# Final expert's last token chunk: output columns computed, accumulated and stored in two halves, on two PSUM banks and two DMA queues

A Trainium2 kernel in raw Bass, reviewed for correctness before it was run.

## The reference

~~~python
import numpy as np
import jax
import jax.numpy as jnp
def _softmax(x, axis=-1):
    return jax.nn.softmax(x, axis=axis)
def _gelu(x):
    return jax.nn.gelu(x, approximate=True)
def _silu(x):
    return jax.nn.silu(x)
def _sigmoid(x):
    return jax.nn.sigmoid(x)
def _layernorm(x, axis=-1, eps=1e-05):
    m = jnp.mean(x, axis=axis, keepdims=True)
    v = jnp.var(x, axis=axis, keepdims=True)
    return (x - m) / jnp.sqrt(v + eps)
def _scatter_add(tgt, idx, src, axis=0):
    return tgt.at[idx].add(src)
def _segment_sum(src, seg, n):
    return jax.ops.segment_sum(src, seg, n)
kernel_name = 'mk_decoder_preln_d1_seqx_r8_ec0aa5'
def setup_inputs(seed: int=0):
    np.random.seed(seed)
    _w = jnp.asarray
    def _rec_inputs():
        import jax
        import jax.numpy as jnp
        _rk = jax.random.key(seed)
        x = -0.000125 + 0.9999 * jax.random.normal(jax.random.fold_in(_rk, 1), (2, 256, 256), jnp.float32)
        _lenS = 256 - jax.random.randint(jax.random.fold_in(_rk, 7), (2,), 0, max(1, 256 // 4) + 1, jnp.int32)
        _lenS2 = 512 - jax.random.randint(jax.random.fold_in(_rk, 8), (2,), 0, max(1, 512 // 4) + 1, jnp.int32)
        _ctx_2048P = jax.random.normal(jax.random.fold_in(_rk, 11), (2, 16, 256), jnp.float32)
        _ctx_2048c = jax.random.dirichlet(jax.random.fold_in(_rk, 511), 0.3 * jnp.ones((16,), jnp.float32), (2, 512))
        _ctx_2048t = jnp.einsum('bsk,bkd->bsd', _ctx_2048c, _ctx_2048P)
        _ctx_2048t = _ctx_2048t * jax.lax.rsqrt(jnp.mean(jnp.square(_ctx_2048t)) + 1e-12) * 0.953939
        ctx_2048 = -0.000514642 + 1.00011 * (_ctx_2048t + 0.3 * jax.random.normal(jax.random.fold_in(_rk, 611), (2, 512, 256), jnp.float32))
        _validS = jnp.arange(256)[None, :] < _lenS[:, None]
        _validS2 = jnp.arange(512)[None, :] < _lenS2[:, None]
        _causal = jnp.tril(jnp.ones((256, 256), dtype=bool))
        mask_BxS2_bk0 = jnp.logical_not(jnp.broadcast_to(_validS2[:, :], (2, 512)))
        return (x, ctx_2048, mask_BxS2_bk0)
    x, ctx_2048, mask_BxS2_bk0 = _rec_inputs()
    def _L0_attn_setup():
        import jax, jax.numpy as jnp
        import numpy as np
        N_HEADS = 16
        key = jax.random.key(seed)
        ks = jax.random.split(key, 9)
        B, S, D = (2, 256, 256)
        s = 0.02
        return {'X': jax.random.normal(ks[0], (B, S, D), jnp.float32), 'Wq': jax.random.normal(ks[1], (D, D), jnp.float32) * s, 'bq': jax.random.normal(ks[2], (D,), jnp.float32) * s, 'Wk': jax.random.normal(ks[3], (D, D), jnp.float32) * s, 'bk': jax.random.normal(ks[4], (D,), jnp.float32) * s, 'Wv': jax.random.normal(ks[5], (D, D), jnp.float32) * s, 'bv': jax.random.normal(ks[6], (D,), jnp.float32) * s, 'Wo': jax.random.normal(ks[7], (D, D), jnp.float32) * s, 'bo': jax.random.normal(ks[8], (D,), jnp.float32) * s}
    _L0_attn_all = _L0_attn_setup()
    _L0_attn_in = {k: v for k, v in _L0_attn_all.items() if k in ('Wq', 'bq', 'Wk', 'bk', 'Wv', 'bv', 'Wo', 'bo')}
    del _L0_attn_all
    def _L0_xattn_setup():
        import jax, jax.numpy as jnp
        import numpy as np
        key = jax.random.key(seed)
        k1, k2, k3 = jax.random.split(key, 3)
        B, S, D, M = (8, 256, 256, 128)
        hidden_states = jax.random.normal(k1, (B, S, D), dtype=jnp.float32)
        memory_tokens = jax.random.normal(k2, (B, M, D), dtype=jnp.float32)
        memory_mask = jax.random.randint(k3, (B, M), 0, 2).astype(jnp.bool_)
        return {'hidden_states': hidden_states, 'memory_tokens': memory_tokens, 'memory_mask': memory_mask}
    _L0_xattn_all = _L0_xattn_setup()
    _L0_xattn_in = {k: v for k, v in _L0_xattn_all.items() if k in ()}
    del _L0_xattn_all
    def _L0_ffn_setup():
        import jax, jax.numpy as jnp
        import numpy as np
        ALPHA = 1.702
        LIMIT = 7.0
        TOP_K = 4
        B, S, H = (1, 128, 256)
        E, D = (16, 256)
        key = jax.random.key(seed)
        ks = jax.random.split(key, 7)
        s = 0.02
        return {'hidden_states': jax.random.normal(ks[0], (B, S, H), dtype=jnp.float32), 'router_weight': jax.random.normal(ks[1], (E, H), dtype=jnp.float32) * s, 'router_bias': jax.random.normal(ks[2], (E,), dtype=jnp.float32) * s, 'gate_up_proj': jax.random.normal(ks[3], (E, H, 2 * D), dtype=jnp.float32) * s, 'gate_up_proj_bias': jax.random.normal(ks[4], (E, 2 * D), dtype=jnp.float32) * s, 'down_proj': jax.random.normal(ks[5], (E, D, H), dtype=jnp.float32) * s, 'down_proj_bias': jax.random.normal(ks[6], (E, H), dtype=jnp.float32) * s}
    _L0_ffn_all = _L0_ffn_setup()
    _L0_ffn_in = {k: v for k, v in _L0_ffn_all.items() if k in ('router_weight', 'router_bias', 'gate_up_proj', 'gate_up_proj_bias', 'down_proj', 'down_proj_bias')}
    del _L0_ffn_all
    return {'x': x, 'ctx_2048': ctx_2048, 'mask_BxS2_bk0': mask_BxS2_bk0, 'L0_attn_Wq': _L0_attn_in['Wq'], 'L0_attn_bq': _L0_attn_in['bq'], 'L0_attn_Wk': _L0_attn_in['Wk'], 'L0_attn_bk': _L0_attn_in['bk'], 'L0_attn_Wv': _L0_attn_in['Wv'], 'L0_attn_bv': _L0_attn_in['bv'], 'L0_attn_Wo': _L0_attn_in['Wo'], 'L0_attn_bo': _L0_attn_in['bo'], 'L0_ffn_router_weight': _L0_ffn_in['router_weight'], 'L0_ffn_router_bias': _L0_ffn_in['router_bias'], 'L0_ffn_gate_up_proj': _L0_ffn_in['gate_up_proj'], 'L0_ffn_gate_up_proj_bias': _L0_ffn_in['gate_up_proj_bias'], 'L0_ffn_down_proj': _L0_ffn_in['down_proj'], 'L0_ffn_down_proj_bias': _L0_ffn_in['down_proj_bias']}
def reference(x, ctx_2048, mask_BxS2_bk0, L0_attn_Wq, L0_attn_bq, L0_attn_Wk, L0_attn_bk, L0_attn_Wv, L0_attn_bv, L0_attn_Wo, L0_attn_bo, L0_ffn_router_weight, L0_ffn_router_bias, L0_ffn_gate_up_proj, L0_ffn_gate_up_proj_bias, L0_ffn_down_proj, L0_ffn_down_proj_bias):
    import jax
    import jax.numpy as jnp
    def _L0_attn_ref(X, Wq, bq, Wk, bk, Wv, bv, Wo, bo):
        import jax, jax.numpy as jnp
        import numpy as np
        N_HEADS = 16
        B, S, D = X.shape
        H = N_HEADS
        d_head = D // H
        scale = jnp.asarray(1.0 / np.sqrt(np.sqrt(d_head)), X.dtype)
        Q = (X @ Wq.T + bq).reshape(B, S, H, d_head) * scale
        K = (X @ Wk.T + bk).reshape(B, S, H, d_head) * scale
        V = (X @ Wv.T + bv).reshape(B, S, H, d_head)
        scores = jnp.einsum('bqhd,bkhd->bhqk', Q, K)
        causal = jnp.tril(jnp.ones((S, S), bool))
        scores = jnp.where(causal[None, None], scores, -jnp.inf)
        attn = jax.nn.softmax(scores.astype(jnp.float32), axis=-1).astype(X.dtype)
        out = jnp.einsum('bhqk,bkhd->bqhd', attn, V).reshape(B, S, D)
        return out @ Wo.T + bo
    def _L0_xattn_ref(hidden_states, memory_tokens, memory_mask):
        import jax, jax.numpy as jnp
        import numpy as np
        B, S, D = hidden_states.shape
        scale = 1.0 / jnp.sqrt(jnp.asarray(D, hidden_states.dtype))
        scores = jnp.einsum('bsd,bmd->bsm', hidden_states, memory_tokens) * scale
        neg_inf = jnp.asarray(-1e+30, scores.dtype)
        scores = jnp.where(memory_mask[:, None, :], scores, neg_inf)
        attn = jax.nn.softmax(scores, axis=-1)
        readout = jnp.einsum('bsm,bmd->bsd', attn, memory_tokens)
        valid_b = jnp.any(memory_mask, axis=-1)
        out = jnp.where(valid_b[:, None, None], readout, jnp.zeros_like(readout))
        return out
    def _L0_ffn_ref(hidden_states, router_weight, router_bias, gate_up_proj, gate_up_proj_bias, down_proj, down_proj_bias):
        import jax, jax.numpy as jnp
        import numpy as np
        ALPHA = 1.702
        LIMIT = 7.0
        TOP_K = 4
        B, S, H = (1, 128, 256)
        E, D = (16, 256)
        batch, seq, hdim = hidden_states.shape
        x = hidden_states.reshape(-1, hdim)
        T = x.shape[0]
        logits = x @ router_weight.T + router_bias
        top_val, top_idx = jax.lax.top_k(logits, TOP_K)
        top_val = jax.nn.softmax(top_val, axis=-1)
        router_scores = jnp.zeros_like(logits).at[jnp.arange(T)[:, None], top_idx].set(top_val)
        gate_up = jnp.einsum('th,ehd->etd', x, gate_up_proj) + gate_up_proj_bias[:, None, :]
        gate = gate_up[..., ::2]
        up = gate_up[..., 1::2]
        gate = jnp.minimum(gate, LIMIT)
        up = jnp.clip(up, -LIMIT, LIMIT)
        glu = gate * jax.nn.sigmoid(gate * ALPHA)
        out = jnp.einsum('etd,edh->eth', (up + 1.0) * glu, down_proj) + down_proj_bias[:, None, :]
        out = out * router_scores.T[:, :, None]
        out = out.sum(axis=0)
        return out.reshape(batch, seq, hdim)
    x = x + _L0_attn_ref(_layernorm(x, axis=-1), L0_attn_Wq, L0_attn_bq, L0_attn_Wk, L0_attn_bk, L0_attn_Wv, L0_attn_bv, L0_attn_Wo, L0_attn_bo)
    x = x + _L0_xattn_ref(_layernorm(x, axis=-1), ctx_2048, mask_BxS2_bk0)
    x = x + _L0_ffn_ref(_layernorm(x, axis=-1), L0_ffn_router_weight, L0_ffn_router_bias, L0_ffn_gate_up_proj, L0_ffn_gate_up_proj_bias, L0_ffn_down_proj, L0_ffn_down_proj_bias)
    return x
_drawn_inputs = setup_inputs
def setup_inputs(seed=0):
    import zlib
    import numpy as np
    out = dict(_drawn_inputs(seed))
    spreads = {}
    factors = {'L0_attn_Wq': 8.0,
     'L0_attn_bq': 8.0,
     'L0_attn_Wk': 8.0,
     'L0_attn_bk': 64.0,
     'L0_attn_Wv': 3.89,
     'L0_attn_bv': 8.0,
     'L0_attn_Wo': 3.657,
     'L0_attn_bo': 3.177,
     'L0_ffn_router_bias': 8.0,
     'L0_ffn_gate_up_proj_bias': 43.906,
     'L0_ffn_down_proj_bias': 6.436,
     'L0_ffn_gate_up_proj': 3.075,
     'L0_ffn_down_proj': 2.695}
    for name, (base, spread) in spreads.items():
        noise = np.random.default_rng([zlib.crc32(name.encode()), seed]).standard_normal(out[name].shape)
        drawn = base * np.exp(spread * noise) if base else spread * noise
        out[name] = jnp.asarray(drawn.astype(out[name].dtype))
    for name, factor in factors.items():
        out[name] = (out[name] * factor).astype(out[name].dtype)
    return out
~~~

## The kernel before

This version passed the check below.

Parts that the change does not touch are left out, as marked.

~~~python
import math
from contextlib import ExitStack
import concourse.bass as bass
from concourse import mybir
F32 = mybir.dt.float32
F32R = mybir.dt.float32r
BF16 = mybir.dt.bfloat16
U8 = mybir.dt.uint8
ALU = mybir.AluOpType
ACT = mybir.ActivationFunctionType
AX = mybir.AxisListType
P = 128
B, S, D = 2, 256, 256
M = 512
H, DH = 16, 16
E, F = 16, 256
TOP_K = 4
T = B * S
NC = T // P
QC = S // P
KD = D // P
KM = M // P
HG = 4
NG = H // HG
G8 = P // DH
BLK = 3
HP = 32
EPS = 1e-5
ALPHA, LIMIT = 1.702, 7.0
GLU_MAX = LIMIT / (1.0 + math.exp(-ALPHA * LIMIT))
NEG = -1e30
HUGE = 3e38
GU = 2 * F * KD
DW = D * KD
ROWS3 = 2 * 32 + E
def decoder_layer(nc, x_d, ctx_d, ctxT_d, wqkv_d, wo_d, params_d, rows_d, mask_d, dbias_d, we_d, out_d):
    ctx = ExitStack()
    with ctx:
        def sb(name, shape, dt=F32):
            return ctx.enter_context(nc.sbuf_tensor(name, shape, dt))
        def sem(name):
            return ctx.enter_context(nc.semaphore(name))
        PS = ctx.enter_context(nc.psum_tensor("PS", [P, 8, 512], F32))
        first_use = ExitStack()
        x = first_use.enter_context(nc.sbuf_tensor("x", [P, NC, D], F32))
        ctxT = first_use.enter_context(nc.sbuf_tensor("ctxT", [P, B * KD, M], F32))
        wqkv = first_use.enter_context(nc.sbuf_tensor("wqkv", [P, 3, KD, D], F32))
# ... lines 48 to 121 left out
        erec = sb("erec", [P, NC])
        score = sb("score", [P, NC, E])
        score3 = sb("score3", [P, NC, ROWS3])
        scoreT = sb("scoreT", [ROWS3, T], F32R)
        XH = sb("XH", [P, KD, T], F32R)
        XL = sb("XL", [P, KD, T], F32R)
# ... lines 128 to 131 left out
        HH = [sb(f"HH{i}", [P, KD, T], F32R) for i in range(2)]
        HL = [sb(f"HL{i}", [P, KD, T], F32R) for i in range(2)]
# ... lines 134 to 141 left out
        cth, ctl = [keys_high0[:, :, :], keys_high1[:, :, :]], [keys_low[:, b * KD:(b + 1) * KD, :] for b in range(B)]
        glu, upc, hid = (pt_flat[:, i * KD * T:(i + 1) * KD * T].rearrange("p (m t) -> p m t", m=KD) for i in range(3))
        acc = x3
        qkv_in = [sem(f"w{n}_in") for n in "qkv"]
        x_in = [sem(f"x_in{c}") for c in range(NC)]
# ... lines 147 to 166 left out
        router_high, router_low = sem("router_high"), sem("router_low")
        cth_done, ctl_done = sem("cth_done"), sem("ctl_done")
        yh_done, yl_done = sem("yh_done"), sem("yl_done")
        xs_done, xbias_done, xexp_done, xpT_done = sem("xs_done"), sem("xbias_done"), sem("xexp_done"), sem("xpT_done")
        xpt_done, xav_done, x3_done = sem("xpt_done"), sem("xav_done"), sem("x3_done")
        xh_done, xl_done = sem("xh_done"), sem("xl_done")
        kh_done, kl_done, qh_done, ql_done = (sem(n) for n in ("kh_done", "kl_done", "qh_done", "ql_done"))
        logit_ps, dlog_done, elog_done, score_done = sem("logit_ps"), sem("dlog_done"), sem("elog_done"), sem("score_done")
        scoreT_ps, scoreT_done, dbias_ps = sem("scoreT_ps"), sem("scoreT_done"), sem("dbias_ps")
        whg_done, wlg_done, whd_done, wld_done = sem("whg_done"), sem("wlg_done"), sem("whd_done"), sem("wld_done")
        gu_done, glu_done, up_done, upc_done = (sem(n) for n in ("gu_done", "glu_done", "up_done", "upc_done"))
        hid_done, hh_done, hl_done, y_done, acc_done = (
            sem(n) for n in ("hid_done", "hh_done", "hl_done", "y_done", "acc_done"))
        out_done = sem("out_done")
        dbias_zero, dbias_split, score3_zero, score_parts = (sem(n) for n in ("dbias_zero", "dbias_split", "score3_zero", "score_parts"))
        XS_BANK, XT_BANK, XV_BANK = (7, 2, 4, 5), (3, 4, 6, 3), (1, 2, 4, 5)
        NV = 2 * B * NG
        Q_BANK = (2, 7)
        TAIL = 2 * NG + 3
        block = ctx.enter_context(nc.Block())
        def wait(eng, s, value):
            if not isinstance(value, int) or value > 0:
                eng.wait_ge(s, value)
        LAST = E - 1
        LAST_BANK = (6, 6, 7, 0)
        PARTS = [(b, m) for b in range(B) for m in range(KD)]
        def all_experts(eng, body, last):
            for e in (0, 1):
                body(e, e, 0)
            with eng.Fori(1, E // 2 - 1) as pair:
                for slot in (0, 1):
                    body(pair * 2 + slot, slot, pair)
            body(LAST - 1, 0, LAST // 2)
            last()
        xv = x_d.rearrange("b (c p) d -> p (b c) d", p=P)
        ov = out_d.rearrange("b (c p) d -> p (b c) d", p=P)
        @block.sync
        def _(sp):
            for c in (0, 2):
                sp.dma_start(x[:, c, :], xv[:, c, :]).then_inc(x_in[c], 16)
            for j in (1, 0, 2):
                sp.dma_start(wqkv[:, j], wqkv_d[:, j]).then_inc(qkv_in[j], 16)
            sp.dma_start(rows[:, :], rows_d.rearrange("(a n) -> a n", a=1).to_broadcast([P, 2 * D + E])).then_inc(row_in, 16)
            for e in range(2):
                sp.dma_start(raw_g[e][:, :], we_d[e, :, 0:GU]).then_inc(raw_g_in[e], 16)
                sp.dma_start(raw_w[e][:, :], we_d[e, :, GU:]).then_inc(raw_w_in[e], 16)
            sp.dma_start(wo[:, :, :], wo_d).then_inc(wo_in, 16)
            sp.dma_start(mask8[:, :], mask_d.rearrange("(a n) -> a n", a=1).to_broadcast([P, B * M])).then_inc(mask_in, 16)
            sp.dma_start(ctxT[:, :, :], ctxT_d).then_inc(ctxT_in, 16)
            sp.dma_start(ctx_sb[:, :, :], ctx_d.rearrange("b (c p) d -> p (b c) d", p=P)).then_inc(ctx_in, 16)
            sp.wait_ge(dbias_zero, 1)
            for block in range(3):
                sp.dma_start(dbias[block * 32:block * 32 + E, :], dbias_d).then_inc(dbias_in, 16)
            with sp.Fori(1, E // 2) as pair:
                for slot in (0, 1):
                    sp.wait_ge(wlg_done, pair * 2 + slot - 1)
                    expert = we_d[bass.ts(pair * 2 + slot, 1)].rearrange("e p n -> p (e n)")
                    sp.dma_start(raw_g[slot][:, :], expert[:, 0:GU]).then_inc(raw_g_in[slot], 16)
                    sp.wait_ge(wld_done, pair * 2 + slot - 1)
                    sp.dma_start(raw_w[slot][:, :], expert[:, GU:]).then_inc(raw_w_in[slot], 16)
            for c in range(NC):
                sp.wait_ge(acc_done, NC * E + c + 1)
                sp.dma_start(ov[:, c, :], acc[:, c, :]).then_inc(out_done, 16)
            sp.wait_ge(out_done, 16 * NC)
        @block.gpsimd
        def _(pool):
            step = [0]
            def link(ins):
                step[0] += 1
                ins.then_inc(const_step, 1)
                pool.wait_ge(const_step, step[0])
            g = nc.gpsimd
            g.memset(warm[:, :], 0.0).then_inc(warm_done, 1)
            g.memset(half[:, :], -0.5)
            g.memset(eps[:, :], EPS).then_inc(eps_done, 1)
            link(g.memset(ident[:, :], 0.0))
            g.affine_select(out=ident[:, :], in_=ident[:, :], compare_op=ALU.not_equal, fill=1.0, base=0,
                            pattern=[[-1, P]], channel_multiplier=1).then_inc(ident_done, 1)
            link(g.memset(headmask[:, :], -DH ** -0.25))
            link(g.affine_select(out=headmask[:, :], in_=headmask[:, :], compare_op=ALU.is_ge, fill=0.0, base=0,
                                 pattern=[[-DH, G8]], channel_multiplier=1))
            g.affine_select(out=headmask[:, :], in_=headmask[:, :], compare_op=ALU.is_ge, fill=0.0, base=DH - 1,
                            pattern=[[DH, G8]], channel_multiplier=-1).then_inc(mask_done, 1)
            link(g.memset(causal[:, :], 0.0))
            for cols in (slice(0, P), slice(2 * P, BLK * P)):
                g.affine_select(out=causal[:, cols], in_=causal[:, cols], compare_op=ALU.is_ge, fill=-NEG, base=0,
                                pattern=[[-1, P]], channel_multiplier=1).then_inc(causal_done, 1)
            g.memset(ones_f[:, :], 1.0)
# ... lines 255 to 259 left out
            def rstds(n):
                chunks = slice((n - 1) % B * QC, (n - 1) % B * QC + QC)
                pool.wait_ge(stat_done, n + 2)
                g.tensor_tensor(rstd[:, chunks], ve[:, chunks], half[:, chunks], ALU.pow).then_inc(rstd_done, 1)
            def add_output_bias():
                pool.wait_ge(row_in, 16)
                for c in range(NC):
                    pool.wait_ge(x_in[c], 16)
                    i = g.tensor_tensor(xb[:, c, :], x[:, c, :], bo_b, ALU.add)
                i.then_inc(xb_done, 1)
            def low_projection(j):
# ... lines 271 to 284 left out
            def low_down(e, slot):
                wait(pool, whd_done, e + 1)
                wait(pool, y_done, (e - 1) * 2)
                g.tensor_tensor(WLd[slot][:, :, :].rearrange("p k d -> p (k d)"), raw_w[slot][:, :],
                                WHd[slot][:, :, :].rearrange("p k d -> p (k d)").bitcast(F32), ALU.subtract
# ... lines 290 to 293 left out
            def masks():
# ... lines 295 to 301 left out
                for b in range(B):
                    g.tensor_scalar(pen[:, b * M:(b + 1) * M], pen[:, b * M:(b + 1) * M], valid[:, b:b + 1], -NEG,
                                    ALU.subtract, ALU.mult).then_inc(pen_done, 1)
            def split_router():
                pool.wait_ge(param_in, 16)
# ... lines 307 to 339 left out
            pool.wait_ge(dbias_split, 1)
            g.tensor_scalar(dbias_high[:, :], dbias_high[:, :].bitcast(F32), low_rows[:, 0:1], None, ALU.mult).then_inc(dbias_split, 1)
            pool.wait_ge(dbias_split, 2)
            g.tensor_tensor(dbias3[:, :], dbias[:, :], dbias_high[:, :].bitcast(F32), ALU.add).then_inc(dbias_split, 1)
            rstds(2)
            rstds(3)
# ... lines 346 to 355 left out
        def _(act):
# ... lines 357 to 386 left out
            def high_down(e, slot, pair):
                act.wait_ge(raw_w_in[slot], pair * 16 + 16)
                wait(act, y_done, (e - 1) * 2)
                a.activation(WHd[slot][:, :, :].rearrange("p k d -> p (k d)"), raw_w[slot][:, :], ACT.Copy
                             ).then_inc(whd_done, 1)
# ... lines 392 to 427 left out
            for v in range(NV + 2):
                if v == 2:
                    high_queries(1)
                if v == NV - 1:
                    high_tokens(7, 4, slice(0, S), yh_done)
                if v < NV:
                    exps(v)
# ... lines 435 to 453 left out
                if v == TAIL:
                    act.wait_ge(lnT_done, 3)
                    a.activation(attT[:, :, 0:S], turned(7, slice(0, S)), ACT.Copy).then_inc(attT_done[0], 1)
                if v == NV:
                    context_exp(0)
# ... lines 459 to 466 left out
            context_take(1)
            high_tokens(7, 7, slice(S, S + P), yh_done)
            high_tokens(3, 8, slice(S + P, T), yh_done)
            context_exp(2)
            context_exp(3)
            act.wait_ge(xs_done, 2)
            context_take(2)
            context_take(3)
            high_tokens(0, 9, slice(0, S), xh_done)
            a.preload_act_table_set("gelu_apprx_sigmoid_and_others")
            act.wait_ge(xs_done, NC)
            high_tokens(6, 10, slice(S, S + P), xh_done)
            high_tokens(4, 11, slice(S + P, T), xh_done)
            act.wait_ge(dlog_done, 1)
            a.activation(elog[:, :, :], dlog[:, :, :], ACT.Tanh, scale=0.125).then_inc(elog_done, 1)
            def expert(e, slot, pair):
# ... lines 483 to 490 left out
                def high(m):
                    act.wait_ge(hid_done, e * 2 + (m + 1))
                    wait(act, y_done, (e - 1) * 2)
                    a.activation(HH[slot][:, m, :], hid[:, m, :], ACT.Copy).then_inc(hh_done, 1)
                take(0)
                take(1)
                high(0)
                high(1)
                if isinstance(e, int) and e == 0:
                    act.wait_ge(scoreT_ps, 1)
                    a.activation(scoreT[:, :], PS[0:ROWS3, 6, :], ACT.Copy).then_inc(scoreT_done, 1)
                if not isinstance(e, int) or e + 2 < E:
                    high_gate_up(e + 2, slot, pair + 1)
                if not isinstance(e, int) or e + 1 < LAST:
                    high_down(e + 1, 1 - slot, pair + slot)
            def last():
                def take(b, m):
                    half_ = slice(b * S, (b + 1) * S)
                    act.wait_ge(gu_done, LAST * 4 + 2 * m + 1)
                    act.wait_ge(hid_done, LAST * KD)
                    a.activation(glu[:, m, half_], PS[:, 2 * m, half_], ACT.Gelu_apprx_sigmoid, bias=gub[:, LAST, 0, m:m + 1]
                                 ).then_inc(glu_done, 1)
                    act.wait_ge(gu_done, LAST * 4 + 2 * m + 2)
                    a.activation(upc[:, m, half_], PS[:, 2 * m + 1, half_], ACT.Identity, bias=bup1[:, LAST, m:m + 1]
                                 ).then_inc(up_done, 1)
                for b in range(B):
                    for m in range(KD):
                        take(b, m)
            all_experts(act, expert, last)
        @block.vector
        def _(dve):
            v_ = nc.vector
            step = [0]
            def link(ins):
                step[0] += 1
                ins.then_inc(dve_step, 1)
                dve.wait_ge(dve_step, step[0])
            def row_stats(src, c):
                v_.bn_stats(stats[:, c, :], src[:, c, :]).then_inc(bn_done, 1)
            def variances(n, chunks):
                dve.wait_ge(bn_done, NC + n * QC)
                for c in chunks:
                    i = v_.bn_aggr(mv[:, c, :], stats[:, c, :])
                link(i)
                cs = slice(chunks[0], chunks[-1] + 1)
                v_.tensor_scalar(ve[:, cs], mv[:, cs, 1], EPS, None, ALU.add).then_inc(stat_done, 1)
            def normalise(src, n, chunks):
                dve.wait_ge(rstd_done, n + 1)
                for c in chunks:
                    v_.tensor_scalar(xn[:, c, :], src[:, c, :], mv[:, c, 0:1], rstd[:, c:c + 1], ALU.subtract, ALU.mult
                                     ).then_inc(xn_done, 1)
            for b in range(B):
                for c in range(b * QC, (b + 1) * QC):
# ... lines 544 to 557 left out
            def take_keys(m):
                dve.wait_ge(k_ps, m + 1)
                v_.tensor_scalar(kT[:, m, :], PS[:, 4 + m, :], bk[:, m:m + 1], DH ** -0.25, ALU.add, ALU.mult
                                 ).then_inc(k_done, 1)
            def take_queries(m):
                dve.wait_ge(q_ps, m + 1)
                for r in range(2):
                    v_.tensor_scalar(qpar[:, m, r, :], PS[:, Q_BANK[m], :], bq[:, m:m + 1], parity[:, r:r + 1], ALU.add, ALU.mult
                                     ).then_inc(q_done, 1)
            def low_queries(m):
                dve.wait_ge(qh_done, m + 1)
                v_.tensor_tensor(ql[m], q2[m], qh[m].bitcast(F32), ALU.subtract).then_inc(ql_done, 1)
            dve.wait_ge(mask_done, 1)
            v_.tensor_reduce(parity[:, :], headmask[:, :].rearrange("p (i r) -> p r i", r=2), AX.X, ALU.add).then_inc(parity_done, 1)
            dve.wait_ge(parity_done, 1)
            dve.wait_ge(param_in, 16)
# ... lines 574 to 577 left out
            def take_values(b):
                for c in range(b * QC, (b + 1) * QC):
                    dve.wait_ge(v_ps, c // 2 * 2 + 2)
                    v_.tensor_tensor(vp[:, c, :, 0:DH], PS[:, 6 + c // 2, (c % 2) * D:(c % 2 + 1) * D].rearrange("p (h d) -> p h d", d=DH),
                                     bv_b.rearrange("p (h d) -> p h d", d=DH), ALU.add).then_inc(v_done, 1)
            def outputs(b, qc, bank):
                dve.wait_ge(back_done, b * QC + qc + 1)
                heads = PS[:, bank, :].rearrange("p (h i) -> p h i", i=HP)
                link(v_.reciprocal(rsum[:, qc, :], heads[:, :, DH]))
                v_.tensor_tensor(att[:, b * QC + qc, :].rearrange("p (h i) -> p h i", i=DH), heads[:, :, 0:DH],
                                 rsum[:, qc, :].unsqueeze(2).to_broadcast([P, H, DH]), ALU.mult).then_inc(att_done, 1)
            def residual(b, j, place):
                dve.wait_ge(proj_done, b * QC + j + 1)
                link(v_.tensor_tensor(x2[:, b * QC + j, :], place, xb[:, b * QC + j, :], ALU.add))
                row_stats(x2, b * QC + j)
            def centre(b):
                cs = slice(b * QC, (b + 1) * QC)
                dve.wait_ge(bn_done, NC + (b + 1) * QC)
                for c in range(b * QC, (b + 1) * QC):
                    i = v_.bn_aggr(mv[:, c, :], stats[:, c, :])
                link(i)
                v_.tensor_scalar(ve[:, cs], mv[:, cs, 1], EPS, None, ALU.add).then_inc(stat_done, 1)
                for c in range(b * QC, (b + 1) * QC):
                    v_.tensor_scalar(xn[:, c, :], x2[:, c, :], mv[:, c, 0:1], None, ALU.subtract).then_inc(xn_done, 1)
            def context_scale(b):
                cs = slice(b * QC, (b + 1) * QC)
                dve.wait_ge(rstd_done, b + 3)
                link(v_.tensor_scalar(xscale[:, cs], rstd[:, cs], D ** -0.5, None, ALU.mult))
            def context_max(c):
                dve.wait_ge(xs_done, c + 1)
                if c >= 2:
                    dve.wait_ge(xpT_done, c - 1)
                link(v_.tensor_tensor_reduce(out=xp[c % 2], in0=PS[:, XS_BANK[c], :], in1=pen[:, c // QC * M:(c // QC + 1) * M],
                                             scale=1.0, scalar=-HUGE, op0=ALU.add, op1=ALU.max, accum_out=xmax[:, c:c + 1]))
                v_.tensor_scalar(xbias[:, c:c + 1], xmax[:, c:c + 1], -1.0, xscale[:, c:c + 1], ALU.mult, ALU.mult
                                 ).then_inc(xbias_done, 1)
            def context_weight(c):
                dve.wait_ge(xexp_done, c + 1)
                link(v_.reciprocal(xrec[:, c:c + 1], xsum[:, c:c + 1]))
                link(v_.tensor_tensor(xrv[:, c:c + 1], xrec[:, c:c + 1], valid[:, c // QC:c // QC + 1], ALU.mult))
            def context_out(c):
                dve.wait_ge(xav_done, c + 1)
                v_.scalar_tensor_tensor(out=x3[:, c, :], in0=PS[:, XV_BANK[c], 0:D], scalar=xrv[:, c:c + 1],
                                        in1=x2[:, c, :], op0=ALU.mult, op1=ALU.add).then_inc(x3_done, 1)
            def context_stats(c):
                dve.wait_ge(x3_done, c + 1)
# ... lines 624 to 701 left out
            context_weight(3)
            low_tokens(0, xh_done, 1, slice(0, S), xl_done)
            context_out(2)
            context_stats(2)
# ... lines 706 to 708 left out
            normalise(x3, 5, (2, 3))
            low_tokens(6, xh_done, 2, slice(S, S + P), xl_done)
            low_tokens(4, xh_done, 3, slice(S + P, T), xl_done)
            dve.wait_ge(logit_ps, 3)
            logit_parts = PS[:, 7, 0:NC * 2 * E].rearrange("p (c h e) -> p c h e", h=2, e=E)
            link(v_.tensor_tensor(logits[:, :, :], logit_parts[:, :, 1, :], rb_b.unsqueeze(1).to_broadcast([P, NC, E]), ALU.add))
            link(v_.tensor_tensor(logits[:, :, :], logit_parts[:, :, 0, :], logits[:, :, :], ALU.add))
            for c in range(NC):
                i = v_.max(top8[:, c, :], logits[:, c, :])
# ... lines 718 to 722 left out
            link(v_.tensor_tensor(eq[:, :, :], logits[:, :, :], kth, ALU.is_equal))
            link(v_.tensor_reduce(cnt[:, :], gt[:, :, :], AX.X, ALU.add))
            v_.tensor_scalar(need[:, :], cnt[:, :], -1.0, float(TOP_K), ALU.mult, ALU.add)
            for c in range(NC):
                i = v_.tensor_tensor_scan(rank[:, c, :], ones_f[:, :], eq[:, c, :], 0.0, ALU.mult, ALU.add)
            link(i)
            dve.wait_ge(elog_done, 1)
            v_.tensor_scalar(root[:, :, :], elog[:, :, :], -1.0, 1.0, ALU.mult, ALU.add)
            link(v_.tensor_tensor(within[:, :, :], rank[:, :, :], need[:, :].unsqueeze(2).to_broadcast([P, NC, E]), ALU.is_le))
            v_.reciprocal(esel[:, :, :], root[:, :, :])
            link(v_.tensor_tensor(sel_eq[:, :, :], eq[:, :, :], within[:, :, :], ALU.mult))
            v_.scalar_tensor_tensor(out=root[:, :, :], in0=elog[:, :, :], scalar=1.0, in1=esel[:, :, :], op0=ALU.add, op1=ALU.mult)
            link(v_.tensor_tensor(sel[:, :, :], sel_eq[:, :, :], gt[:, :, :], ALU.add))
            link(v_.tensor_tensor(esel[:, :, :], root[:, :, :], root[:, :, :], ALU.mult))
            link(v_.tensor_tensor(elog[:, :, :], esel[:, :, :], esel[:, :, :], ALU.mult))
            link(v_.tensor_tensor(esel[:, :, :], elog[:, :, :], sel[:, :, :], ALU.mult))
            link(v_.tensor_reduce(etot[:, :], esel[:, :, :], AX.X, ALU.add))
            link(v_.reciprocal(erec[:, :], etot[:, :]))
            link(v_.tensor_tensor(score[:, :, :], esel[:, :, :], erec[:, :].unsqueeze(2).to_broadcast([P, NC, E]), ALU.mult))
            dve.wait_ge(score3_zero, 1)
            high, low_, again = (score3[:, :, n * 32:n * 32 + E] for n in range(3))
            link(v_.tensor_copy(high.bitcast(F32R), score[:, :, :]))
            v_.tensor_tensor(low_, score[:, :, :], high, ALU.subtract)
            v_.tensor_copy(again, high).then_inc(score_done, 1)
            def weighted_sum(e, slot, chunks):
                for c in chunks:
                    if c % 2 == 0:
                        dve.wait_ge(y_done, e * 2 + (c // 2 + 1))
                    dve.wait_ge(acc_done, e * NC + (c + 1))
                    v_.scalar_tensor_tensor(out=acc[:, c, :], in0=PS[:, 4 + 2 * slot + c // 2, (c % 2) * D:(c % 2 + 1) * D],
                                            scalar=score[:, c, bass.ds(e, 1)], in1=acc[:, c, :], op0=ALU.mult, op1=ALU.add
                                            ).then_inc(acc_done, 1)
            def expert(e, slot, pair):
                def product(m):
# ... lines 757 to 760 left out
                    wait(dve, hl_done, e * 2 + (m - 1))
                    v_.scalar_tensor_tensor(out=hid[:, m, :], in0=glu[:, m, :], scalar=GLU_MAX, in1=upc[:, m, :],
                                            op0=ALU.min, op1=ALU.mult).then_inc(hid_done, 1)
                def low(m):
                    dve.wait_ge(hh_done, e * 2 + (m + 1))
                    v_.tensor_tensor(HL[slot][:, m, :], hid[:, m, :], HH[slot][:, m, :].bitcast(F32), ALU.subtract
                                     ).then_inc(hl_done, 1)
                product(0)
                product(1)
                low(0)
                if isinstance(e, int) and e == 0:
                    low(1)
                    for c in range(NC):
                        dve.wait_ge(dbias_ps, c // 2 * 2 + 2)
                        v_.tensor_tensor(acc[:, c, :], PS[:, 6 + c // 2, (c % 2) * D:(c % 2 + 1) * D], x3[:, c, :], ALU.add
                                         ).then_inc(acc_done, 1)
                else:
                    low(1)
                    weighted_sum(e - 1, 1 - slot, range(NC))
            def last():
                first = LAST * KD + 1
                def product(b, m):
                    half_, n = slice(b * S, (b + 1) * S), b * KD + m
                    dve.wait_ge(up_done, first + n)
                    v_.tensor_scalar(upc[:, m, half_], upc[:, m, half_], 1.0 - LIMIT, 1.0 + LIMIT, ALU.max, ALU.min
                                     ).then_inc(upc_done, 1)
                    dve.wait_ge(glu_done, first + n)
                    dve.wait_ge(upc_done, first + n)
                    dve.wait_ge(hl_done, LAST * KD)
                    v_.scalar_tensor_tensor(out=hid[:, m, half_], in0=glu[:, m, half_], scalar=GLU_MAX, in1=upc[:, m, half_],
                                            op0=ALU.min, op1=ALU.mult).then_inc(hid_done, 1)
                for b in range(B):
                    for m in range(KD):
                        product(b, m)
                weighted_sum(LAST - 1, 0, range(NC))
                for c in range(NC):
                    dve.wait_ge(y_done, LAST * 2 + max(c, 1))
                    dve.wait_ge(acc_done, LAST * NC + c + 1)
                    v_.scalar_tensor_tensor(out=acc[:, c, :], in0=PS[:, LAST_BANK[c], (c % 2) * D:(c % 2 + 1) * D],
                                            scalar=score[:, c, LAST:E], in1=acc[:, c, :], op0=ALU.mult, op1=ALU.add
                                            ).then_inc(acc_done, 1)
            all_experts(dve, expert, last)
        @block.tensor
        def _(pe):
            t = nc.tensor
            def transposes(src, b, bank, ready, count):
                for j in range(QC):
                    pe.wait_ge(ready, count - QC + j + 1)
                    for k in range(KD):
                        i = t.transpose(PS[:, bank, (k * 2 + j) * P:(k * 2 + j + 1) * P],
                                        src[:, b * QC + j, k * P:(k + 1) * P], ident[:, :])
                i.then_inc(lnT_done, 1)
            def turn_chunk(src, c, bank):
                for k in range(KD):
                    i = t.transpose(PS[:, bank, k * P:(k + 1) * P], src[:, c, k * P:(k + 1) * P], ident[:, :])
                i.then_inc(lnT_done, 1)
            pe.wait_ge(warm_done, 1)
            def keep_warm(bank, n):
                for _ in range(n):
                    t.matmul(PS[:, bank, :], warm[:, 0:P], warm[:, :], start=True, stop=True)
            keep_warm(7, 10)
            pe.wait_ge(ident_done, 1)
            for b in range(B):
                transposes(xn, b, b, xn_done, (b + 1) * QC)
            def project_heads(j, m, bank, done):
                cols = slice(m * P, (m + 1) * P)
                pe.wait_ge(wqkv_high_done[j], 1)
                for k in range(KD):
                    t.matmul(PS[:, bank, :], wqkv_high[:, j, k, cols], XH[:, k, :], start=(k == 0), stop=False)
                for k in range(KD):
                    t.matmul(PS[:, bank, :], wqkv_high[:, j, k, cols], XL[:, k, :], start=False, stop=False)
                pe.wait_ge(wqkv_low_done[j], 1)
                for k in range(KD):
                    i = t.matmul(PS[:, bank, :], wqkv_low[:, j, k, cols], XH[:, k, :], start=False, stop=(k == KD - 1))
                i.then_inc(done, 1)
            def first_heads(j, m, bank, done):
                cols = slice(m * P, (m + 1) * P)
                pe.wait_ge(wqkv_high_done[j], 1)
                for b in range(B):
                    tokens = slice(b * S, (b + 1) * S)
                    pe.wait_ge(tH_done, b + 1)
                    for k in range(KD):
                        t.matmul(PS[:, bank, tokens], wqkv_high[:, j, k, cols], XH[:, k, tokens], start=(k == 0), stop=False)
                    pe.wait_ge(wqkv_low_done[j], 1)
                    for k in range(KD):
                        t.matmul(PS[:, bank, tokens], wqkv_low[:, j, k, cols], XH[:, k, tokens], start=False, stop=False)
                    pe.wait_ge(tL_done, b + 1)
                    for k in range(KD):
                        i = t.matmul(PS[:, bank, tokens], wqkv_high[:, j, k, cols], XL[:, k, tokens], start=False, stop=(k == KD - 1))
                i.then_inc(done, 1)
            first_heads(1, 0, 4, k_ps)
# ... lines 852 to 864 left out
            def scores(v):
# ... lines 866 to 876 left out
                outs = [PS[:, 2 * (v % 3) + j, :] for j in range(2)]
                tiles = [slice(HP * (2 * pair + j), HP * (2 * pair + j + 1)) for j in range(2)]
                for out, tile in zip(outs, tiles):
                    t.matmul(out[:, 0:P], qpar[tile, g, r, b * S:b * S + P], kT[tile, g, b * S:b * S + P],
# ... lines 881 to 1050 left out
            def down(e, slot):
                pe.wait_ge(hl_done, e * 2 + 2)
                pe.wait_ge(wld_done, e + 1)
                wait(pe, acc_done, e * NC)
                for c in range(NC):
                    n = 0
                    for k in range(KD):
                        for hh, w in ((HH, WHd), (HL, WHd), (HH, WLd)):
                            i = t.matmul(PS[:, 4 + 2 * slot + c // 2, (c % 2) * D:(c % 2 + 1) * D], hh[slot][:, k, c * P:(c + 1) * P],
                                         w[slot][:, k, :], start=(n == 0), stop=(n == 3 * KD - 1))
                            n += 1
                    if c % 2 == 1:
                        i.then_inc(y_done, 1)
            def weighted_biases():
                pe.wait_ge(scoreT_done, 1)
                pe.wait_ge(dbias_split, 3)
                for c in range(NC):
                    t.matmul(PS[:, 6 + c // 2, (c % 2) * D:(c % 2 + 1) * D], scoreT[:, c * P:(c + 1) * P], dbias3[:, :], start=True, stop=True
                             ).then_inc(dbias_ps, 1)
            def both(e, slot, pair):
                if not isinstance(e, int) or e + 1 < E:
                    gate_up(e + 1, 1 - slot)
                if isinstance(e, int) and e == 0:
                    weighted_biases()
                down(e, slot)
            def last():
                pe.wait_ge(raw_w_in[1], 16 * E // 2)
                weights = raw_w[1][:, :].rearrange("p (k d) -> p k d", k=KD)
                for c in range(NC):
                    if c % QC == 0:
                        pe.wait_ge(hid_done, LAST * KD + (c // QC + 1) * KD)
                        pe.wait_ge(acc_done, LAST * NC - NC + QC + c)
                    for k in range(KD):
                        i = t.matmul(PS[:, LAST_BANK[c], (c % 2) * D:(c % 2 + 1) * D], hid[:, k, c * P:(c + 1) * P],
                                     weights[:, k, :], start=(k == 0), stop=(k == KD - 1))
                    if c >= 1:
                        i.then_inc(y_done, 1)
            all_experts(pe, both, last)
def kernel(**inputs):
    import numpy as np
    import concourse.bacc as bacc
    from concourse.bass_utils import run_bass_kernel_spmd
    a = {n: np.ascontiguousarray(v) for n, v in inputs.items()}
    def rows_in(w):
        return w.reshape(-1, P, w.shape[-1]).transpose(1, 0, 2)
    heads = np.arange(H).reshape(KD, HG, 2).transpose(0, 2, 1).reshape(-1)
    order = (heads[:, None] * DH + np.arange(DH)).reshape(-1)
    wqkv = np.stack([rows_in(w.T) for w in (a["L0_attn_Wq"], a["L0_attn_Wk"], a["L0_attn_Wv"][order])], axis=1)
    wo = rows_in(a["L0_attn_Wo"].T[order])
    gub = a["L0_ffn_gate_up_proj_bias"].reshape(E, KD, P, 2).transpose(2, 0, 3, 1)
    params = np.concatenate([a["L0_attn_bq"].reshape(KD, P).T, a["L0_attn_bk"].reshape(KD, P).T, gub.reshape(P, -1),
                             rows_in(a["L0_ffn_router_weight"].T).reshape(P, -1)], axis=1)
    rows = np.concatenate([a["L0_attn_bv"][order], a["L0_attn_bo"], a["L0_ffn_router_bias"]])
    gup = a["L0_ffn_gate_up_proj"].reshape(E, KD, P, F, 2).transpose(0, 2, 1, 4, 3).reshape(E, P, GU)
    down = a["L0_ffn_down_proj"].reshape(E, KD, P, D).transpose(0, 2, 1, 3).reshape(E, P, DW)
    ctxT = a["ctx_2048"].transpose(2, 0, 1).reshape(KD, P, B, M).transpose(1, 2, 0, 3).reshape(P, B * KD, M)
    arrays = {
        "x_d": a["x"], "ctx_d": a["ctx_2048"], "ctxT_d": ctxT, "wqkv_d": wqkv, "wo_d": wo, "params_d": params,
        "rows_d": rows, "mask_d": a["mask_BxS2_bk0"].reshape(-1), "dbias_d": a["L0_ffn_down_proj_bias"],
        "we_d": np.concatenate([gup, down], axis=2),
    }
    arrays = {n: np.ascontiguousarray(v) for n, v in arrays.items()}
    nc = bacc.Bacc("TRN2", target_bir_lowering=False, num_devices=1)
    args = [nc.dram_tensor(n, v.shape, mybir.dt.from_np(v.dtype), kind="ExternalInput").ap() for n, v in arrays.items()]
    out = nc.dram_tensor("out_d", (B, S, D), F32, kind="ExternalOutput").ap()
# ... lines 1116 to 1119 left out
~~~

## The change

The tail of the kernel is a chain of matmul, accumulate and store for the last 128-token chunk of the last expert. The change splits that chunk by output columns into two halves of 128, gives the second half its own PSUM bank (bank 1) so that VectorE can drain the first half while TensorE computes the second, and stores each half as soon as it is ready. The first half leaves from the SP queue and the second from the ACT queue, so the two issue costs overlap. Semaphore counts on `y_done`, `acc_done` and `out_done` each grow by one step to cover the extra piece.

~~~diff
--- before.py
+++ after.py
@@ -187,9 +187,11 @@
         def wait(eng, s, value):
             if not isinstance(value, int) or value > 0:
                 eng.wait_ge(s, value)
         LAST = E - 1
-        LAST_BANK = (6, 6, 7, 0)
+        LAST_BANK = (6, 6, 7, 0, 1)
+        HALF = D // 2
+        last_cols = [slice(j * HALF, (j + 1) * HALF) for j in range(2)]
         PARTS = [(b, m) for b in range(B) for m in range(KD)]
         def all_experts(eng, body, last):
             for e in (0, 1):
                 body(e, e, 0)
@@ -223,12 +225,14 @@
                     expert = we_d[bass.ts(pair * 2 + slot, 1)].rearrange("e p n -> p (e n)")
                     sp.dma_start(raw_g[slot][:, :], expert[:, 0:GU]).then_inc(raw_g_in[slot], 16)
                     sp.wait_ge(wld_done, pair * 2 + slot - 1)
                     sp.dma_start(raw_w[slot][:, :], expert[:, GU:]).then_inc(raw_w_in[slot], 16)
-            for c in range(NC):
+            for c in range(NC - 1):
                 sp.wait_ge(acc_done, NC * E + c + 1)
                 sp.dma_start(ov[:, c, :], acc[:, c, :]).then_inc(out_done, 16)
-            sp.wait_ge(out_done, 16 * NC)
+            sp.wait_ge(acc_done, NC * E + NC)
+            sp.dma_start(ov[:, NC - 1, last_cols[0]], acc[:, NC - 1, last_cols[0]]).then_inc(out_done, 16)
+            sp.wait_ge(out_done, 16 * (NC + 1))
         @block.gpsimd
         def _(pool):
             step = [0]
             def link(ins):
@@ -515,8 +519,10 @@
                                  ).then_inc(up_done, 1)
                 for b in range(B):
                     for m in range(KD):
                         take(b, m)
+                act.wait_ge(acc_done, NC * E + NC + 1)
+                act.dma_start(ov[:, NC - 1, last_cols[1]], acc[:, NC - 1, last_cols[1]]).then_inc(out_done, 16)
             all_experts(act, expert, last)
         @block.vector
         def _(dve):
             v_ = nc.vector
@@ -792,13 +798,19 @@
                 for b in range(B):
                     for m in range(KD):
                         product(b, m)
                 weighted_sum(LAST - 1, 0, range(NC))
-                for c in range(NC):
+                for c in range(NC - 1):
                     dve.wait_ge(y_done, LAST * 2 + max(c, 1))
                     dve.wait_ge(acc_done, LAST * NC + c + 1)
                     v_.scalar_tensor_tensor(out=acc[:, c, :], in0=PS[:, LAST_BANK[c], (c % 2) * D:(c % 2 + 1) * D],
                                             scalar=score[:, c, LAST:E], in1=acc[:, c, :], op0=ALU.mult, op1=ALU.add
+                                            ).then_inc(acc_done, 1)
+                for j, cols in enumerate(last_cols):
+                    dve.wait_ge(y_done, LAST * 2 + NC - 1 + j)
+                    dve.wait_ge(acc_done, LAST * NC + NC)
+                    v_.scalar_tensor_tensor(out=acc[:, NC - 1, cols], in0=PS[:, LAST_BANK[NC - 1 + j], cols],
+                                            scalar=score[:, NC - 1, LAST:E], in1=acc[:, NC - 1, cols], op0=ALU.mult, op1=ALU.add
                                             ).then_inc(acc_done, 1)
             all_experts(dve, expert, last)
         @block.tensor
         def _(pe):
@@ -1075,17 +1087,22 @@
                 down(e, slot)
             def last():
                 pe.wait_ge(raw_w_in[1], 16 * E // 2)
                 weights = raw_w[1][:, :].rearrange("p (k d) -> p k d", k=KD)
-                for c in range(NC):
+                for c in range(NC - 1):
                     if c % QC == 0:
                         pe.wait_ge(hid_done, LAST * KD + (c // QC + 1) * KD)
                         pe.wait_ge(acc_done, LAST * NC - NC + QC + c)
                     for k in range(KD):
                         i = t.matmul(PS[:, LAST_BANK[c], (c % 2) * D:(c % 2 + 1) * D], hid[:, k, c * P:(c + 1) * P],
                                      weights[:, k, :], start=(k == 0), stop=(k == KD - 1))
                     if c >= 1:
                         i.then_inc(y_done, 1)
+                for j, cols in enumerate(last_cols):
+                    for k in range(KD):
+                        i = t.matmul(PS[:, LAST_BANK[NC - 1 + j], cols], hid[:, k, (NC - 1) * P:NC * P], weights[:, k, cols],
+                                     start=(k == 0), stop=(k == KD - 1))
+                    i.then_inc(y_done, 1)
             all_experts(pe, both, last)
 def kernel(**inputs):
     import numpy as np
     import concourse.bacc as bacc
~~~

## The check

The check is the build for the chip, then a run in the instruction-level simulator with its race detector on. The run must end, and the outputs must be finite and agree with the reference within bounds. The ways it can end:

A. it passes
B. a data race: two accesses to the same memory (SBUF, PSUM or DRAM) that nothing orders, a PSUM bank conflict among them
C. a semaphore race: a wait that different increments can meet, or an increment or clear that is not ordered with a wait and can change what the wait sees
D. deadlock or hang: instructions wait on each other for ever, whether the build finds the cycle, the simulator stops, or the run times out
E. NaN or inf turns up in an output or on the way
F. wrong values: finite, but they differ from the reference by more than the check allows
G. a read of memory that was never written or still holds another tile's data, or an access out of bounds
H. the build refuses the kernel: no space, an operand or instruction that the hardware rules do not allow, or a check of the builder such as low-precision accumulation
I. the chip stops the program with an error

## The review, before the run

Constants used: NC=4, E=16, LAST=15, KD=2, QC=2, D=256, HALF=128.

**PSUM banks 0 and 1.** This is the riskiest part. Bank 1 is a new target for the last down projection, and it still held the `up` half of expert 15's gate/up for m=0. ScalarE reads banks 0 to 3 in `take(b, m)`, raising `glu_done` and `up_done`.
- VectorE's `product(1, 1)` waits for `up_done` and `glu_done` at `first + n` = 31+3 = 34, which covers all four takes, and then raises `hid_done` to 34.
- TensorE at c=2 waits `hid_done` >= 30+2·2 = 34, and the two half matmuls follow in program order. Every ScalarE read of banks 0 and 1 is therefore finished before they are written.
- The old chunk 3 used columns 256:512 of bank 0. The new halves use 0:128 of bank 0 and 128:256 of bank 1, and VectorE reads the same `LAST_BANK[NC - 1 + j], cols`.

**Bank collisions while overlapping.** VectorE reads bank 0 while TensorE writes bank 1, so no bank is shared. Chunk 2 is in bank 7 while bank 0 is written. Chunks 0 and 1 share bank 6, but c=0 still waits `max(c, 1)`, so TensorE has left that bank. `weighted_sum(14, 0)` reads banks 4 and 5. By the PSUM page of the Trainium skill, `start=True` clears accumulate bits over the whole bank. Each half now has a bank of its own, so neither can disturb the other.

**`y_done`.** Fifteen `down` calls give 30. Chunk 1 gives 31, chunk 2 gives 32, and the halves give 33 and 34. VectorE waits 31, 31, 32, then `LAST * 2 + NC - 1 + j` = 33 and 34. These match.

**`acc_done`.** The initial four plus fifteen weighted sums give 64. Chunks 0 to 2 give 65, 66 and 67; the halves give 68 and 69.
- SP waits 65, 66, 67 and then `NC * E + NC` = 68.
- ACT waits `NC * E + NC + 1` = 69.
- Both halves wait `LAST * NC + NC` = 64 before reading `acc[:, 3]`, which covers expert 14's write of that chunk.
- All increments come from VectorE in order, so no wait is ambiguous.

**`out_done`.** Three full chunks and one half come from SP and one half from ACT, so 5·16 = 80 = `16 * (NC + 1)`. The only wait shown asks for the whole total, so unordered completions across two queues cannot satisfy it early. It also covers the ACT store before the kernel ends.

**`acc` in flight.** SP's store reads columns 0:128 while VectorE writes 128:256 of the same rows. The bytes are disjoint, and the write of each half precedes its own store through `acc_done`.

**Output in DRAM.** The two stores write alternating 512-byte runs of the same rows from two queues with nothing between them. Earlier stores covered separate contiguous blocks, so this interleaving is new. The bytes do not overlap; only a tracker that compares bounding ranges would object.

**Deadlock.** ACT's new wait follows its last `take`, and no other engine needs ACT after that. VectorE's last operation needs only TensorE, which needs only `hid_done`, `acc_done` and `raw_w_in`.

**Shapes and rules.**
- The matmul takes `hid[:, k, 384:512]` as stationary and `weights[:, k, cols]` of 128 fp32 columns as moving, into 128 partitions by 128 fp32.
- `score[:, 3, 15:16]` is [P, 1].
- A plain DMA from ACT is a hardware-descriptor DMA, which the DMA page allows alongside SP.
- `ov` and `last_cols` are defined before the engine blocks.

**Uninitialised reads and numerics.** Together the halves write every column that VectorE reads, and every column of `acc[:, 3]` is stored. Each element is still the sum of the same two fp32 products.

The place that deserves the least trust is the pair of interleaved output stores on separate queues, followed by the new reuse of bank 1. The byte ranges and the `up_done` → `hid_done` chain close both.

Chances: A 0.93, B 0.03, C 0.01, D 0.01, E 0.00, F 0.01, G 0.00, H 0.01, I 0.00.

Forecast: A

## The result

The version passed the check. It also gave the right result on a Trainium2 chip.

## An earlier try

An earlier version of this change failed with a data race:

~~~text
RaceCondition: Single-core race (core 0)
READ(x3) without proper synchronization with prior op WRITE(x3) which is DVE instruction #437, but this READ is only synchronized with DVE instructions through #436.
Prior Instruction I-1411 : DVE TensorScalarPtr wait:S[acc_done]>=60 out=[dt.float32@x3_set+768:[[1024, 128], [1, 256]]] in=[dt.float32@PS_set+2816:[[4096, 128], [1, 256]], dt.float32@score_set+62:[[64, 128], [1, 1]], dt.float32@x3_set+768:[[1024, 128], [1, 256]]] op0=AluOpType.mult reverse0=False op1=AluOpType.add reverse1=False apply_transpose=False is_tensor_scalar_addr=False is_scalar_tensor_tensor=True is_tensor_tensor_scan=False negate_second_output=False  update:S[acc_done]++1
Current Instruction I-1422 : DVE TensorScalarPtr wait:S[y_done]>=33 out=[dt.float32@x3_set+768:[[1024, 128], [1, 128]]] in=[dt.float32@PS_set:[[4096, 128], [1, 128]], dt.float32@score_set+63:[[64, 128], [1, 1]], dt.float32@x3_set+768:[[1024, 128], [1, 128]]] op0=AluOpType.mult reverse0=False op1=AluOpType.add reverse1=False apply_transpose=False is_tensor_scalar_addr=False is_scalar_tensor_tensor=True is_tensor_tensor_scan=False negate_second_output=False  update:S[acc_done]++1
~~~

From that version to this one:

~~~diff
--- before.py
+++ after.py
@@ -801,18 +801,19 @@
                 weighted_sum(LAST - 1, 0, range(NC))
                 for c in range(NC - 1):
                     dve.wait_ge(y_done, LAST * 2 + max(c, 1))
                     dve.wait_ge(acc_done, LAST * NC + c + 1)
                     v_.scalar_tensor_tensor(out=acc[:, c, :], in0=PS[:, LAST_BANK[c], (c % 2) * D:(c % 2 + 1) * D],
                                             scalar=score[:, c, LAST:E], in1=acc[:, c, :], op0=ALU.mult, op1=ALU.add
                                             ).then_inc(acc_done, 1)
                 for j, cols in enumerate(last_cols):
                     dve.wait_ge(y_done, LAST * 2 + NC - 1 + j)
+                    dve.wait_ge(acc_done, LAST * NC + NC)
                     v_.scalar_tensor_tensor(out=acc[:, NC - 1, cols], in0=PS[:, LAST_BANK[NC - 1 + j], cols],
                                             scalar=score[:, NC - 1, LAST:E], in1=acc[:, NC - 1, cols], op0=ALU.mult, op1=ALU.add
                                             ).then_inc(acc_done, 1)
             all_experts(dve, expert, last)
         @block.tensor
         def _(pe):
             t = nc.tensor
             def transposes(src, b, bank, ready, count):
                 for j in range(QC):
~~~

## Which parts matter

Each of these was run through the same check:

- the change without its part at lines 227 to 230 (from `for c in range(NC):`) of the kernel before: failed with a data race ("RaceCondition: Single-core race (core 0) / WRITE(x3) without proper synchronization with prior op READ(x3) that updates out_done to 64, but this WRITE only waited on out_done >= 0. The prior op is SDMA packets on HWDGE queue of SP (qSPDynamicHW) engines 0,1,2,3,4,5,6,7,8,9,10,11,12,13,14,15 (#48 on engine 0). / Prior Instruction I-114 :  SP DMACopy wait:S[acc_done]>=68 out=[dt.float32@out_d_set+98304:[[256, 128], [1, 256]]] in=[dt.float32@x3_set+768:[[1024, 128], [1, 256]]] queue=qSPDynamicHW mode=Copy oob_is_err=True cce_op=AluOpType.bypass single_packe")
- the change without its part at lines 519 to 519 (from `all_experts(act, expert, last)`) of the kernel before: deadlocked ("DeadlockException: Deadlock detected! / simulate(): machine quiescent with 5 timeline(s) still parked — deadlock: /   core 0 I-2455: parked on SemWait { wait: SyncWait { sync_type: semaphore, id: 201, ant_name: Some("out_done"), wait_mode: sem_ge_imm, wait_value: Some(80), wait_reg: None }, receive_overhead_ns: 0 }")
- the change without its part at lines 801 to 801 (from `).then_inc(acc_done, 1)`) of the kernel before: deadlocked ("DeadlockException: Deadlock detected! / simulate(): machine quiescent with 5 timeline(s) still parked — deadlock: /   core 0 I-114: parked on SemWait { wait: SyncWait { sync_type: semaphore, id: 200, ant_name: Some("acc_done"), wait_mode: sem_ge_imm, wait_value: Some(68), wait_reg: None }, receive_overhead_ns: 0 }")

## Why

**The read of `acc[:, 3]` on VectorE.** This is the place that failed before. `acc = x3`, and `weighted_sum(LAST - 1, 0, range(NC))` writes chunk 3 just before the last expert's own sums. That write waits for `acc_done` at 14·4+4 = 60, as I-1411 shows, and raises it to 64.

The loop `for c in range(NC - 1):` then waits for 61, 62 and 63. The 63 at c=2 covers expert 14's write of chunk 2 and stops one increment short of chunk 3. Taking c=3 out of the loop therefore also took out the wait for 64.

The earlier try had only the `y_done` wait before the halves. The race detector named I-1422, the half at j=0 with `y_done` >= 33, as synchronized through #436 when the writer was #437. The one added line, `dve.wait_ge(acc_done, LAST * NC + NC)`, asks for 64, and that is the whole difference between the race and the pass. Program order on VectorE did not count as ordering.

**SP's store against the second half.** SP now sends `last_cols[0]` after `acc_done` >= 68, the increment of the first half. VectorE may write columns 128:256 meanwhile, because the store does not read them. With the old SP loop kept, the store after 68 took all 256 columns. The run reported the write to `x3` as unordered with that DMA, which "updates out_done to 64". The store has to be as narrow as the increment it waits for.

**`acc_done` total.** Sixty-four increments precede the last expert, the three whole chunks give 67, and the halves give 68 and 69. SP waits for 68 after its three chunk stores, and ACT waits for 69 after its last `take`. With the VectorE halves left out, the count ends at 67 and SP parks on 68, as that run shows.

**`out_done` total.** Four stores from SP and one from ACT give 80, which is `16 * (NC + 1)`. The ACT store is the last statement of ACT's `last()`, and SP's wait is the last statement on SP. Without the store, four stores give 64 and SP parks on 80, as that run shows. In the full version ACT's new wait is on `acc_done`, which VectorE raises without waiting for ACT's store, so it closes no cycle.

**Banks 0 and 1.** ScalarE reads them in `take`. `product(1, 1)` waits for `up_done` and `glu_done` at 34 and raises `hid_done` to 34. TensorE waits for that 34 at c=2, and the halves follow in program order. The `y_done` values 33 and 34 match the waits of the two halves.

Giving each half its own bank lets TensorE write bank 1 while VectorE reads bank 0. The Trainium skill's page "PSUM — Partial Sum Buffer" says that a matmul write and a VectorE access to one bank and quadrant collide even at disjoint columns. Both halves in one bank would need an extra or a later wait (not run).

**What is not settled.** No run left out the TensorE part or the bank choice. The second pass of the 64 wait, at j=1, looks redundant after j=0, but that was not run. Whether the split saves time is not shown. The two output stores interleave 512-byte runs; the detector accepted them.

## On a chip

This version gave the right result on a Trainium2 chip, which leaves open any timing that the run did not happen to produce. The earlier try's missing wait might have gone unseen there: the Trainium skill's page "VectorE: DVE Perf Modes" says a same-engine read-after-write without a semaphore can read stale data, but also that one intervening VectorE instruction removed it in measurement, and three whole-chunk sums stood in between. That version is not shown on a chip.

## The review in hindsight

The forecast was right. The deciding step was "Both halves wait `LAST * NC + NC` = 64 before reading `acc[:, 3]`, which covers expert 14's write of that chunk", which is the line the earlier try lacked.

The review gave that step one line, and did not note that the c=2 wait ends at 63. It put the least trust in the interleaved output stores instead. Comparing the removed c=3 trip with its replacement would have shown that no earlier wait on VectorE covers this one.

One sentence is wrong as written: "no other engine needs ACT after that". SP's last wait needs the `out_done` increment of ACT's store, and the run without that store deadlocked on 80. The review's own count under `out_done` says as much. The conclusion survives because ACT's store waits on `acc_done` from VectorE, and VectorE does not wait for that store.

"The sum of the same two fp32 products" is also loose: each element accumulates two matmuls over 128 rows each.

## What to carry to other kernels

When a loop's last trip is peeled off and split, list every wait the trip performed and check that each piece still has it, including waits on the same engine's earlier writes. The previous trip's wait can fall exactly one increment short, as 63 against 64 did here. Then recount each semaphore against every engine that waits on it, and make each store no wider than the write its wait covers: the runs with a part left out ended in a data race or a deadlock.
